# A change to a kernel

A Trainium2 kernel in raw Bass. Each change is traced through the code before it is run; then its result is given, and at the end why.

## The inputs

The reference program's inputs, by name, type and shape:

~~~text
x: float32 [2, 512, 512]
ctx_2048: float32 [2, 1024, 512]
mask_BxS2_bk0: bool [2, 1024]
L0_attn_wq: float32 [512, 2048]
L0_attn_wk: float32 [512, 512]
L0_attn_wv: float32 [512, 128]
L0_attn_wo: float32 [512, 512]
L0_ffn_Wg: float32 [2, 512, 8]
L0_ffn_bg: float32 [2, 8]
L0_ffn_Wup: float32 [6, 512, 256]
L0_ffn_bup: float32 [6, 256]
L0_ffn_Wsw: float32 [6, 256, 256]
L0_ffn_bsw: float32 [6, 256]
L0_ffn_Wdn: float32 [6, 256, 512]
L0_ffn_bdn: float32 [6, 512]
L0_ffn_Wsu: float32 [512, 512]
L0_ffn_bsu: float32 [512]
L0_ffn_Wsa: float32 [256, 256]
L0_ffn_bsa: float32 [256]
L0_ffn_Wsd: float32 [512, 512]
L0_ffn_bsd: float32 [512]
L1_attn_W_Q: float32 [16, 512, 128]
L1_attn_W_K: float32 [16, 512, 128]
L1_attn_W_V: float32 [16, 512, 128]
L1_attn_W_O: float32 [16, 128, 512]
L1_attn_b_Q: float32 [16, 128]
L1_attn_b_K: float32 [16, 128]
L1_attn_b_V: float32 [16, 128]
L1_attn_b_O: float32 [512]
L1_ffn_W1: float32 [7, 512, 512]
L1_ffn_Wg: float32 [7, 512, 512]
L1_ffn_W2: float32 [7, 512, 512]
L1_ffn_Ws1: float32 [512, 512]
L1_ffn_Wsg: float32 [512, 512]
L1_ffn_Ws2: float32 [512, 512]
L1_ffn_gate_w: float32 [512, 7]
L1_ffn_gate_b: float32 [7]
L1_ffn_biases: float32 [7]
~~~

## The kernel

This version passes the check below. Parts that the changes do not touch are left out, as marked.

~~~python
from contextlib import ExitStack
import numpy as np
import concourse.bass as bass
from concourse import mybir
ALU = mybir.AluOpType
ACT = mybir.ActivationFunctionType
AX = mybir.AxisListType
F32 = mybir.dt.float32
F16 = mybir.dt.float16
F32R = mybir.dt.float32r
BF16 = mybir.dt.bfloat16
U8 = mybir.dt.uint8
I32 = mybir.dt.int32
U32 = mybir.dt.uint32
P = 128
B, S, D = 2, 512, 512
NT = B * S // P
KD = D // P
QT = S // P
S2 = 1024
CT = S2 // P
H = 16
DQK = 128
KVH = 4
REP = H // KVH
DV = D // H
# ... lines 27 to 30 left out
TILES = 30
EPS = 1e-5
NEG = -2.0 ** 100
XS = 2.0 ** 5
WS = 2.0 ** 8
PS_ = 2.0 ** 10
# ... lines 37 to 39 left out
def need(engine, sem, value):
    if isinstance(value, int) and value <= 0:
        return
    engine.wait_ge(sem, value)
# ... lines 44 to 46 left out
def products(pe, out, a, b, start=True, stop=True):
    pe.matmul(out, a[0], b[0], start=start, stop=False, skip_group_check=True)
    pe.matmul(out, a[0], b[1], start=False, stop=False, skip_group_check=True)
    return pe.matmul(out, a[1], b[0], start=False, stop=stop, skip_group_check=True)
def plain(a):
    return a.bitcast(F32) if a.dtype == F32R else a
class Core:
    def __init__(self, nc, ctx, inputs, out):
        self.nc, self.ctx, self.inp, self.out = nc, ctx, inputs, out
        self.n = 0
        self.sems = []
        self.X = self.sb(ctx, "X", [P, NT, D], F32)
        self.XTh = self.sb(ctx, "XTh", [P, KD, B * S], F16)
        self.XTl = self.sb(ctx, "XTl", [P, KD, B * S], F16)
        self.ident = self.sb(ctx, "ident", [P, P], F32)
        self.identb = self.sb(ctx, "identb", [P, P], BF16)
        self.eps = self.sb(ctx, "eps", [P, 1], F32)
        self.PS = ctx.enter_context(nc.psum_tensor("PS", [P, 8, 512], F32))
# ... lines 65 to 67 left out
        self.values = (nc.dram_tensor("values_hi", [B, CT * P, H * (DV + 1)], F16, kind="Internal").ap(),
                       nc.dram_tensor("values_lo", [B, CT * P, D], F16, kind="Internal").ap())
        self.rows = nc.dram_tensor("rows", [B * S, D], F32, kind="Internal").ap()
        self.sums = nc.dram_tensor("sums", [B * S + P, D], F32, kind="Internal").ap()
# ... lines 72 to 78 left out
    def sem(self, ctx, name):
        self.n += 1
        if not self.sems:
            ctx.callback(self.free_sems)
        self.sems.append(self.nc.alloc_semaphore(f"{name}_{self.n}"))
        return self.sems[-1]
# ... lines 85 to 99 left out
class Norm:
    LATE = 3
    def __init__(self, c, ctx, ready, banks, to=None, norm=True, X=None, store=False):
        self.c, self.ready, self.banks, self.norm, self.to_dram = c, ready, banks, norm, store
        self.X = c.X if X is None else X
        self.XTh, self.XTl, self.scale = to or (c.XTh, c.XTl, XS)
# ... lines 106 to 120 left out
    def moments(self, dve, t):
        nc = self.c.nc
        dve.wait_ge(*self.ready(t))
        nc.vector.bn_stats(self.stats[:, t, :], self.X[:, t, :]).then_inc(self.stats_done, 1)
        dve.wait_ge(self.stats_done, t + 1)
        nc.vector.bn_aggr(self.mv[:, t, :], self.stats[:, t, :]).then_inc(self.mv_done, 1)
    def root(self, act, t):
        act.wait_ge(self.mv_done, t + 1)
        self.c.nc.scalar.activation(self.std[:, t:t + 1], self.mv[:, t, 1:2], ACT.Sqrt,
                                    bias=self.c.eps[:]).then_inc(self.std_done, 1)
    def factors(self, dve, t):
        nc = self.c.nc
        dve.wait_ge(self.std_done, t + 1)
        nc.vector.reciprocal(self.rstd[:, t:t + 1], self.std[:, t:t + 1]).then_inc(self.rstd_done, 1)
        dve.wait_ge(self.rstd_done, t + 1)
        nc.vector.scalar_tensor_tensor(out=self.shift[:, t:t + 1], in0=self.mv[:, t, 0:1], scalar=-1.0,
                                       in1=self.rstd[:, t:t + 1], op0=ALU.mult, op1=ALU.mult).then_inc(self.shift_done, 1)
    def normalize(self, act, t):
        act.wait_ge(self.shift_done, t + 1)
        self.c.nc.scalar.activation(self.X[:, t, :], self.X[:, t, :], ACT.Identity, bias=self.shift[:, t:t + 1],
                                    scale=self.rstd[:, t:t + 1]).then_inc(self.normed, 1)
    def bank(self, t):
        return self.c.PS[:, self.banks[t % len(self.banks)], :]
    def turn(self, pe, t):
# ... lines 145 to 153 left out
    def high(self, act, t):
        act.wait_ge(self.turned, t + 1)
        self.c.nc.scalar.activation(self.XTh[:, :, t * P:(t + 1) * P], self.bank(t).rearrange("p (k q) -> p k q", k=KD),
                                    ACT.Copy, scale=self.scale).then_inc(self.xt_hi, 1)
    def low(self, dve, t):
        part = (slice(None), slice(None), slice(t * P, (t + 1) * P))
        dve.wait_ge(self.xt_hi, t + 1)
        self.c.nc.vector.scalar_tensor_tensor(out=self.XTl[part], in0=self.bank(t).rearrange("p (k q) -> p k q", k=KD),
                                              scalar=self.scale, in1=plain(self.XTh[part]), op0=ALU.mult,
                                              op1=ALU.subtract).then_inc(self.xt_lo, 1)
    def dve_step(self, dve, t):
        if self.norm and t < NT:
            self.moments(dve, t)
        if self.norm and 1 <= t <= NT:
            self.factors(dve, t - 1)
        if not self.to_dram and 3 <= t < NT + 3:
            self.low(dve, t - 3)
    def act_step(self, act, t):
        if self.norm and t < NT:
            self.root(act, t)
        if self.norm and 1 <= t <= NT:
            self.normalize(act, t - 1)
        if not self.to_dram and 2 <= t < NT + 2:
            self.high(act, t - 2)
    def pe_step(self, pe, t):
        if not self.to_dram and 2 <= t < NT + 2:
            self.turn(pe, t - 2)
    def late(self, step, engine):
        for t in range(NT, NT + self.LATE):
            step(engine, t)
    def store(self, sp):
        if self.to_dram:
            y = self.c.out.rearrange("(t p) d -> p t d", p=P)
            for t in range(NT):
# ... lines 188 to 227 stand in the diff
        self.w32 = c.sb(ctx, "gate_w32", [P, KD, NE], F32)
        self.wh = c.sb(ctx, "gate_wh", [P, KD, NE], F32R)
        self.wl = c.sb(ctx, "gate_wl", [P, KD, NE], F32R)
        self.bb = c.sb(ctx, "gate_bias", [P, NE], F32)
        self.arrived = ctx.enter_context(c.nc.semaphore(f"gate_arrived_{c.n}"))
        self.parts = ctx.enter_context(c.nc.semaphore(f"gate_parts_{c.n}"))
    def load(self, sp):
        sp.dma_start(self.w32[:], self.wg.rearrange("(k p) n -> p k n", p=P)).then_inc(self.arrived, 16)
        sp.dma_start(self.bb[:], self.bias.partition_broadcast(P)).then_inc(self.arrived, 16)
    def split(self, dve):
        dve.wait_ge(self.arrived, 32)
        self.c.nc.vector.tensor_copy(self.wh[:], self.w32[:]).then_inc(self.parts, 1)
        dve.wait_ge(self.parts, 1)
        self.c.nc.vector.tensor_tensor(self.wl[:], self.w32[:], plain(self.wh[:]), ALU.subtract).then_inc(self.parts, 1)
class Gate:
# ... lines 243 to 246 left out
        self.XTh, self.XTl, _ = c.wide
# ... lines 248 to 258 left out
        self.gates = c.sem(ctx, "gates")
# ... lines 260 to 264 left out
    def logits(self, pe, r):
        of = self.inputs[r]
        pe.wait_ge(of.parts, 2)
        for b in range(B):
            for k in range(KD):
                tok = slice(b * S, (b + 1) * S)
# ... lines 271 to 273 left out
    def turn(self, pe, r):
        for b in range(B):
            pe.wait_ge(self.copied, B * r + b + 1)
            for q in range(QT):
                t = b * QT + q
                last = pe.transpose(self.c.PS[:, self.BANK, t * NE:(t + 1) * NE], self.gT[:, b, q * P:(q + 1) * P],
                                    self.c.ident[0:NE, 0:NE])
        last.then_inc(self.gates, 1)
# ... lines 282 to 326 left out
        self.before32, self.before, self.ones = sb("before32", [P, P + NT + 1]), sb("before", [P, P], BF16), sb("ones", [P, P], BF16)
        self.arrived = ctx.enter_context(c.nc.semaphore("route_arrived"))
        self.parts = ctx.enter_context(c.nc.semaphore("route_parts"))
    def load(self, sp):
        c = self.c
        sp.dma_start(self.w32[:], self.wg.rearrange("(k p) n -> p k n", p=P)).then_inc(self.arrived, 16)
        sp.dma_start(self.bb[:], self.bias.partition_broadcast(P)).then_inc(self.arrived, 16)
        sp.dma_start(self.sel_b[:], self.selection.partition_broadcast(P)).then_inc(self.arrived, 16)
        sp.dma_start(self.below[:], c.inp["c_below"].partition_broadcast(P)).then_inc(self.arrived, 16)
        sp.dma_start(self.small[:], c.inp["c_small"].partition_broadcast(P)).then_inc(self.arrived, 16)
        sp.dma_start(self.before32[:], c.inp["c_before"]).then_inc(self.arrived, 16)
# ... lines 338 to 357 left out
        self.small, self.before, self.ones = of.small, of.before, of.ones
        n = self.Q
        sb = lambda name, shape, dt=F32: c.sb(ctx, name, shape, dt)
        sem = lambda name: c.sem(ctx, name)
# ... lines 362 to 375 left out
        self.ft, self.first, self.eq7, self.bt = take([n, 8]), take([n, n]), take([n, n]), take([n, n])
# ... lines 377 to 384 left out
        self.low, self.tile = sb("low", [P, 3 * NT]), sb("tile", [P, 3 * NT])
# ... lines 386 to 391 left out
        self.ring, self.due = sb("ring", [1, TILES], I32), sb("due", [1, TILES], I32)
        self.products_done, self.copied, self.gates = sem("gate_products"), sem("gate_copied"), sem("gates")
# ... lines 394 to 466 left out
        each = lambda a: a[:].unsqueeze(1).broadcast_to([P, NT, n])
# ... lines 468 to 531 left out
        tiles = self.small[:, 8:8 + TILES].unsqueeze(1).broadcast_to([P, 3 * NT, TILES])
# ... lines 533 to 554 left out
        tiles = self.small[0:1, 8:8 + TILES].unsqueeze(2).broadcast_to([1, TILES, n])
# ... lines 556 to 575 left out
        high, low = self.shares[:, :, 0:TILES], self.shares[:, :, TILES:2 * TILES]
# ... lines 577 to 583 left out
def phase_ffn1(c, W, gate, **end):
    nc = c.nc
    ENTRIES = NE + 1
    LOADS = 3 * ENTRIES
    XR = 3
    with ExitStack() as ctx:
        sb = lambda name, shape, dt=F32: c.sb(ctx, name, shape, dt)
        sem = lambda name: c.sem(ctx, name)
        WB = sb("WB", [P, SLOTS, 6, KD, D], F16)
# ... lines 593 to 598 left out
        route = Router(c, ctx, gate, WB[:, 4].rearrange("p i k n -> p (i k n)").bitcast(F32))
# ... lines 600 to 606 left out
        x_in = [sem(f"x{i}_in") for i in range(XR)]
        x_turned, x_hi, x_lo = sem("x_turned"), sem("x_hi"), sem("x_lo")
        g_turned = sem("g_turned")
        shared_done, down_done, out_done = sem("shared_done"), sem("down_done"), sem("out_done")
        added = sem("added")
        norm = Norm(c, ctx, lambda t: (sums_in[t], 16) if t < QT else (added, t + 1), (0, 1), **end)
        block = ctx.enter_context(nc.Block())
# ... lines 614 to 923 left out
        self.stage, self.high, self.low = tensors[0:3], [tensors[3:6]], [tensors[6:9]]
# ... lines 925 to 934 left out
    def load(self, sp, n, e):
        for i in range(3):
            need(sp, self.w_lo, self.CH * (n - 1) + self.LAST[i])
            src = (self.dram[i][e].rearrange("(k p) n -> p k n", p=P) if isinstance(e, int) else
                   self.dram[i][bass.ds(e, 1)].rearrange("e (k p) n -> p (e k) n", p=P))
            sp.dma_start(self.stage[i][:], src).then_inc(self.w_in[i], 16)
# ... lines 941 to 954 left out
    XTh, XTl, _ = c.wide
# ... lines 956 to 959 left out
    N = ROUNDS * NE
# ... lines 961 to 976 left out
        gate = Gate(c, ctx, W, gates)
# ... lines 978 to 991 left out
        added = c.sem(ctx, "added")
        doubled = c.sem(ctx, "doubled")
        middle = Norm(c, ctx, lambda t: (added, NT * (NE - 1) + t + 1), (2, 3), X=Y, norm=False, to=c.wide)
        norm = Norm(c, ctx, lambda t: (added, NT * (N - 1) + t + 1), (0, 1), **end)
        block = ctx.enter_context(nc.Block())
# ... lines 997 to 1316 left out
class Attn1Front:
    GH = 4
    W = GH * DQK
# ... lines 1320 to 1325 left out
        self.stage, self.high, self.low = [v[0], qk[0], qk[1]], [v[1], qk[2], qk[4]], [v[2], qk[3], qk[5]]
        self.Vh, self.Vl, self.q32, self.Pr = weights.place([
            ("Vh", [P, NT, self.W], F16), ("Vl", [P, NT, self.W], F16), ("q32", [P, 2, 2, S], F32), ("Pr", [P, QT, S], F32)])
        self.tri32, self.triT32, self.bo = weights.place(
            [("tri32", [P, P], F32), ("triT32", [P, P], F32), ("bo", [P, D], F32)], 4 * (B * CT * D - 2 * P - D))
        sem = lambda name: ctx.enter_context(c.nc.semaphore(f"attn1_{name}"))
        self.w_in = [sem(f"w{i}_in") for i in range(4)]
        self.const_in, self.w_hi, self.w_lo = sem("const_in"), sem("w_hi"), sem("w_lo")
        self.v_done, self.v_hi, self.v_lo = sem("v_done"), sem("v_hi"), sem("v_lo")
# ... lines 1335 to 1362 left out
        tok = slice(t * P, (t + 1) * P)
# ... lines 1364 to 1383 left out
        KS, QS, Vh, Vl, self.tri, self.triT = Region(c, c.nc.sbuf_usable_end // 32 * 32 - size, size).place(names)
        self.KS, self.QS, self.Vh, self.Vl = [KS], [QS], [Vh], [Vl]
        sem = lambda name: ctx.enter_context(c.nc.semaphore(f"cross1_{name}"))
# ... lines 1387 to 1390 left out
        for n, part in enumerate((0, 1, 0)):
# ... lines 1392 to 1398 left out
        for n, part in enumerate((self.c.XTh, self.c.XTh, self.c.XTl)):
            sp.dma_start(self.QS[g][n * DV:(n + 1) * DV], part[rows, :, b * S:(b + 1) * S]).then_inc(self.stack_in[g], 16)
    def load_values(self, sp, b):
        for part, to in zip(self.c.values, (self.Vh[b][:].rearrange("p t h e -> p t (h e)"), self.Vl[b][:])):
            sp.dma_start(to, part[b].rearrange("(t p) n -> p t n", p=P)).then_inc(self.values_in[b], 16)
def phase_attn1(c, front, cross, **end):
# ... lines 1405 to 1409 left out
    SC = 1.0 / float(np.sqrt(DQK)) / (XS * XS)
    with ExitStack() as ctx:
        sb = lambda name, shape, dt: c.sb(ctx, name, shape, dt)
        sem = lambda name: c.sem(ctx, name)
# ... lines 1414 to 1417 left out
        Vh, Vl, q32, Pr = front.Vh, front.Vl, front.q32, front.Pr
        v_done, v_lo = front.v_done, front.v_lo
# ... lines 1420 to 1434 left out
        s_done, max_done, bias_done = sem("s_done"), sem("max_done"), sem("bias_done")
# ... lines 1436 to 1438 left out
        o_done, added = sem("o_done"), sem("added")
        norm = Norm(c, ctx, lambda t: (added, NT * (NG - 1) + t + 1), (2, 3), **end)
        block = ctx.enter_context(nc.Block())
        @block.sync
        def _(sp):
            def load(g):
                for i in range(4):
                    need(sp, w_lo, 4 * (g - 1) + i + 1)
                    front.load(sp, g, i)
# ... lines 1448 to 1458 left out
            def z_part(g, u, uu):
                hh, b = divmod(uu, B)
                to = slice(b * S, (b + 1) * S)
                pool.wait_ge(z_act, 2 * u + 2)
                nc.gpsimd.tensor_tensor(Zl[:, hh, to], z32[:, uu % 2, :], Zh[:, hh, to], ALU.subtract).then_inc(z_lo, 1)
# ... lines 1464 to 1498 left out
            def turn(u, half):
                for qt in (2 * half, 2 * half + 1):
                    pe.wait_ge(norm_done, QT * u + qt + 1)
                    need(pe, pt_lo, QT * u + qt - 1)
                    for kt in range(qt + 1):
                        last = pe.transpose(c.PS[:, 4 + qt % 2, kt * P:(kt + 1) * P], Pr[:, qt, kt * P:(kt + 1) * P],
                                            c.ident[:])
                    last.then_inc(t_done, 1)
# ... lines 1507 to 1670 left out
        def _(dve):
# ... lines 1672 to 1696 left out
            def normalize(u, uu, qt):
                i = (uu % 2) * QT + qt
                w = (qt + 1) * P
                dve.wait_ge(inv_done, QT * u + qt + 1)
                nc.vector.tensor_scalar(Pr[:, qt, 0:w], Pr[:, qt, 0:w], rinv[:, i:i + 1], None,
                                        ALU.mult).then_inc(norm_done, 1)
# ... lines 1703 to 1711 left out
            def turned(u, uu, qt):
                dve.wait_ge(pt_hi, QT * u + qt + 1)
                part = (slice(None), uu % 2, slice(0, qt + 1), slice(qt * P, (qt + 1) * P))
# ... lines 1715 to 1717 left out
            def body(g, more):
                first = isinstance(g, int) and g == 0
# ... lines 1720 to 1764 left out
            nc.vector.tensor_scalar(bq[:], bq[:], XS, None, ALU.mult).then_inc(const_done, 1)
# ... lines 1766 to 1769 left out
            norm.late(norm.dve_step, dve)
def phase_attn0(c, **end):
    nc = c.nc
    U = REP * B
    N = KVH * U
    SC = 1.0 / float(np.sqrt(DQK)) / (XS * XS)
    NS = 3
    HALF = DQK // 2
    VW = DV + 1
# ... lines 1779 to 1784 stand in the diff
    def turn_columns(j):
        first = SO0[TURNS[j][0]]
        return first, first + sum(SP0[qt] for qt in TURNS[j])
    def tiles(u):
        if not 0 <= u < N:
# ... lines 1790 to 1795 stand in the diff
        return g, b, hh
    with ExitStack() as ctx:
        sb = lambda name, shape, dt: c.sb(ctx, name, shape, dt)
        sem = lambda name: c.sem(ctx, name)
        wq32 = sb("wq32", [P, KD, REP * DQK], F32)
        wk32 = sb("wk32", [P, KD, DQK], F32)
        wv32 = sb("wv32", [P, KD, KVH * DV], F32)
        wo32 = sb("wo32", [P, KD, D], F32)
# ... lines 1804 to 1806 left out
        woh, wol = sb("woh", [P, KD, D], F16), sb("wol", [P, KD, D], F16)
        cos, sin = sb("cos", [P, S], F32), sb("sin", [P, S], F32)
        mask = sb("mask", [P, 9 * P], F32)
        Vh, Vl = sb("Vh", [P, NT, KVH, VW], F16), sb("Vl", [P, NT, KVH, VW], F16)
# ... lines 1811 to 1815 left out
        Z = sb("Z", [P, NT, D], F32)
        ZTh, ZTl = sb("ZTh", [P, KD, B * S], F16), sb("ZTl", [P, KD, B * S], F16)
# ... lines 1818 to 1820 left out
        wv_hi, wv_lo, wo_hi, wo_lo = sem("wv_hi"), sem("wv_lo"), sem("wo_hi"), sem("wo_lo")
        w_hi, w_lo = sem("w_hi"), sem("w_lo")
        v_done, v_hi, v_lo, ones_done = sem("v_done"), sem("v_hi"), sem("v_lo"), sem("ones_done")
        a_done, a_cos, a_half = sem("a_done"), sem("a_cos"), sem("a_half")
        r_sin, r_sum, r_hi, r_lo = sem("r_sin"), sem("r_sum"), sem("r_hi"), sem("r_lo")
        s_done, max_done, exp_done = sem("s_done"), sem("max_done"), sem("exp_done")
        t_done, pt_hi, pt_lo = sem("t_done"), sem("pt_hi"), sem("pt_lo")
        z_done, inv_done, z_out = sem("z_done"), sem("inv_done"), sem("z_out")
# ... lines 1829 to 1837 stand in the diff
        def _(sp):
            def load(g):
# ... lines 1840 to 1852 stand in the diff
            norm.store(sp)
        @block.gpsimd
        def _(pool):
            def rotate(n):
                q = n % 2
                pool.wait_ge(a_half, 2 * n + 2)
# ... lines 1859 to 1863 left out
            def low(n):
                g, b, hh = tile(n)
                u = KVH * B * g + REP * b + hh - 1
                hi, lo = (Kh[:, b, :], Kl[:, b, :]) if hh == 0 else (Qh[:, u % 2, :], Ql[:, u % 2, :])
                pool.wait_ge(r_hi, n + 1)
                nc.gpsimd.tensor_tensor(lo, r32[:, n % 2, :], hi, ALU.subtract).then_inc(r_lo, 1)
            nc.gpsimd.memset(zero[:], 0.0).then_inc(zeroed, 1)
            nc.gpsimd.memset(Vh[:, :, :, DV:VW], XS).then_inc(ones_done, 1)
# ... lines 1872 to 1880 stand in the diff
            def project(n, k):
                g, b, hh = tile(n)
                if k == 0:
                    pe.wait_ge(w_lo, (REP + 1) * g + hh + 1)
                    need(pe, a_half, 2 * (n - 1))
                last = products(pe, c.PS[:, n % 2, :], (wh[:, g, hh, k, :], wl[:, g, hh, k, :]),
                                (c.XTh[:, k, b * S:(b + 1) * S], c.XTl[:, k, b * S:(b + 1) * S]),
# ... lines 1888 to 1890 left out
            def scores(u, qt):
                b = u // REP % B
                if qt == 0:
                    pe.wait_ge(r_lo, tiles(u)[-1] + 1)
                need(pe, max_done, QT * u + qt + 1 - len(SCORE_BANKS))
                bank = score_bank(u, qt)
                tok = slice(qt * P, (qt + 1) * P)
# ... lines 1898 to 1902 left out
            def turn(u, j):
                pe.wait_ge(exp_done, QT * u + TURNS[j][-1] + 1)
                need(pe, pt_lo, NTU * u + j - 1)
                first, _ = turn_columns(j)
# ... lines 1907 to 1912 left out
            def values(u):
# ... lines 1914 to 1916 left out
                for qt in range(QT):
                    for i, kt in enumerate(KT0[qt]):
                        part = slice(SO0[qt] + i * P, SO0[qt] + (i + 1) * P)
                        last = products(pe, z_bank[:, qt, :], (PTh[:, u % 2, part], PTl[:, u % 2, part]),
                                        (Vh[:, b * QT + kt, g, :], Vl[:, b * QT + kt, g, :]),
                                        start=(i == 0), stop=(i == len(KT0[qt]) - 1))
                last.then_inc(z_done, 1)
# ... lines 1924 to 1980 stand in the diff
                act.wait_ge(a_cos, n + 1)
                need(act, r_sum, n - 1)
                for to, of in ((slice(0, HALF), slice(HALF, DQK)), (slice(HALF, DQK), slice(0, HALF))):
                    nc.scalar.activation(t2[to, n % 2, :], c.PS[of, n % 2, :], ACT.Copy, scale=1.0 / WS).then_inc(a_half, 1)
            def rotated(n):
                g, b, hh = tile(n)
                u = KVH * B * g + REP * b + max(hh - 1, 0)
                act.wait_ge(r_sum, n + 1)
                need(act, s_done, QT * (u - (REP if hh == 0 else 1)))
                nc.scalar.activation(Kh[:, b, :] if hh == 0 else Qh[:, u % 2, :], r32[:, n % 2, :], ACT.Copy).then_inc(r_hi, 1)
            def exp(u, qt):
                i = (u % 2) * QT + qt
                w = SP0[qt]
                act.wait_ge(max_done, QT * u + qt + 1)
                nc.scalar.activation(Pr[:, u % 2, qt, 0:w], Pr[:, u % 2, qt, 0:w], ACT.Exp, bias=nbias[:, i:i + 1],
                                     scale=-1.0).then_inc(exp_done, 1)
            def turned(u, j):
                act.wait_ge(t_done, NTU * u + j + 1)
                if j == 0:
                    need(act, z_done, u - 1)
# ... lines 2001 to 2035 stand in the diff
                if hh < 2:
                    dve.wait_ge(wk_in if hh == 0 else wq_in, 16 * (g + 1))
                src = wk32[:] if hh == 0 else wq32[:, :, (hh - 1) * DQK:hh * DQK]
                nc.vector.tensor_scalar(wh[:, g, hh], src, WS, None, ALU.mult).then_inc(w_hi, 1)
                dve.wait_ge(w_hi, (REP + 1) * g + hh + 1)
                nc.vector.scalar_tensor_tensor(out=wl[:, g, hh], in0=src, scalar=WS, in1=wh[:, g, hh],
                                               op0=ALU.mult, op1=ALU.subtract).then_inc(w_lo, 1)
# ... lines 2043 to 2047 left out
            def maximum(u, qt):
# ... lines 2049 to 2051 left out
                part = slice(SO0[qt], SO0[qt] + SP0[qt])
                nc.vector.tensor_tensor_reduce(out=Pr[:, u % 2, qt, 0:SP0[qt]], in0=score_bank(u, qt)[:, 0:SP0[qt]],
                                               in1=mask[:, part], scale=-SC, scalar=FAR, op0=ALU.add, op1=ALU.min,
                                               accum_out=nbias[:, i:i + 1]).then_inc(max_done, 1)
            def turned(u, j):
                dve.wait_ge(pt_hi, NTU * u + j + 1)
                first, last = turn_columns(j)
                nc.vector.scalar_tensor_tensor(
                    out=PTl[:, u % 2, first:last], in0=c.PS[:, 4 + (NTU * u + j) % 2, 0:last - first], scalar=PS_,
                    in1=PTh[:, u % 2, first:last], op0=ALU.mult, op1=ALU.subtract).then_inc(pt_lo, 1)
            def outputs(u):
                g, b, hh = u // U, u // REP % B, u % REP
                dve.wait_ge(z_done, u + 1)
                nc.vector.reciprocal(rinv[:, u % 2, :].unsqueeze(2), z_bank[:, :, DV:VW]).then_inc(inv_done, 1)
                dve.wait_ge(inv_done, u + 1)
                first = (REP * g + hh) * DV
                nc.vector.tensor_tensor(Z[:, b * QT:(b + 1) * QT, first:first + DV], z_bank[:, :, 0:DV],
                                        rinv[:, u % 2, :].unsqueeze(2).broadcast_to([P, QT, DV]), ALU.mult).then_inc(z_out, 1)
            def output_weights():
                dve.wait_ge(wo_in, 16)
                nc.vector.tensor_scalar(woh[:], wo32[:], WS, None, ALU.mult).then_inc(wo_hi, 1)
                dve.wait_ge(wo_hi, 1)
                nc.vector.scalar_tensor_tensor(out=wol[:], in0=wo32[:], scalar=WS, in1=woh[:],
                                               op0=ALU.mult, op1=ALU.subtract).then_inc(wo_lo, 1)
# ... lines 2076 to 2132 stand in the diff
    NC = B * CT
    with ExitStack() as ctx:
        sb = lambda name, shape, dt: c.sb(ctx, name, shape, dt)
        sem = lambda name: c.sem(ctx, name)
        C32 = weights.context
        Ch, Cl = sb("Ch", [P, NC, D], F16), sb("Cl", [P, NC, D], F16)
# ... lines 2139 to 2143 left out
        Vh = sb("Vh", [P, NC, H, DV + 1], F16)
# ... lines 2145 to 2148 left out
        c_in, m_in = [sem(f"c{i}_in") for i in range(NC // 2)], sem("m_in")
# ... lines 2150 to 2153 left out
        s_done, max_done, bias_done = sem("s_done"), sem("max_done"), sem("bias_done")
        exp_done, inv_done, val_done = sem("exp_done"), sem("inv_done"), sem("val_done")
        t_done, pt_hi, pt_lo = sem("t_done"), sem("pt_hi"), sem("pt_lo")
        z_done, added = sem("z_done"), sem("added")
        norm = Norm(c, ctx, lambda t: (added, t + 1), (0, 1, 2, 3), **end)
        block = ctx.enter_context(nc.Block())
# ... lines 2160 to 2165 left out
        def _(sp):
            tiles = c.inp["ctx"].rearrange("b (t p) d -> p (b t) d", p=P)
# ... lines 2168 to 2184 left out
        def _(pool):
            nc.gpsimd.memset(Vh[:, :, :, DV:], XS).then_inc(values_made, 1)
            for t in range(NC):
                pool.wait_ge(c_hi, t + 1)
                nc.gpsimd.tensor_copy(Vh[:, t, :, 0:DV], Ch[:, t, :].rearrange("p (h e) -> p h e", h=H)).then_inc(values_made, 1)
            weights.split_lo(pool, 0, 0)
# ... lines 2191 to 2343 left out
def phase_cross1(c, cross, **end):
    nc = c.nc
    SC = 1.0 / float(np.sqrt(DV)) / (XS * XS)
# ... lines 2347 to 2349 left out
    N = B * H
# ... lines 2351 to 2355 left out
    with ExitStack() as ctx:
        sb = lambda name, shape, dt: c.sb(ctx, name, shape, dt)
        sem = lambda name: c.sem(ctx, name)
# ... lines 2359 to 2364 left out
        KS, QS, Vh, Vl, tri, triT = cross.KS, cross.QS, cross.Vh, cross.Vl, cross.tri, cross.triT
# ... lines 2366 to 2372 left out
        s_done, max_done = sem("s_done"), sem("max_done")
# ... lines 2374 to 2377 left out
        inv_done, z_out, added = sem("inv_done"), sem("z_out"), sem("added")
        norm = Norm(c, ctx, lambda t: (added, H * (t // QT + 1)), (0, 1, 2, 3), **end)
        block = ctx.enter_context(nc.Block())
# ... lines 2381 to 2421 left out
            def add(n):
                b, h, _, _ = head(n)
                pool.wait_ge(z_out, n + 1)
                x = c.X[:, b * QT:(b + 1) * QT, h * DV:(h + 1) * DV]
                nc.gpsimd.tensor_tensor(x, x, z[:, n % 2], ALU.add).then_inc(added, 1)
# ... lines 2427 to 2522 left out
        def _(dve):
# ... lines 2524 to 2539 left out
            def output(n):
# ... lines 2541 to 2573 left out
def mixture_and_attention(c, W, cross):
    with ExitStack() as ctx:
        wide = c.region(ctx, "wide_or_projections", 8 * KD * B * S)
        c.wide = (*wide.place([(n, [P, KD, B * S], F32R) for n in ("XRh", "XRl")]), 1.0)
        weights = ExpertWeights(c, ctx)
        phase_cross0(c, weights, to=c.wide)
        sums = c.region(ctx, "sums_or_projections", 4 * NT * D)
        Y, = sums.place([("Y", [P, NT, D], F32)])
        front = Attn1Front(c, ctx, sums, wide, weights.region)
        phase_ffn0(c, W, weights, c.gates, Y, front)
        phase_attn1(c, front, cross)
def decoder(nc, inputs, out, phases):
    ctx = ExitStack()
    with ctx:
        c = Core(nc, ctx, inputs, out)
        W = c.sb(ctx, "W", [P, NT, NE], F32)
# ... lines 2590 to 2596 stand in the diff
    lambda c, W, cross: phase_attn0(c),
    mixture_and_attention,
    lambda c, W, cross: phase_cross1(c, cross),
    lambda c, W, cross: phase_ffn1(c, W, c.route, store=True),
# ... lines 2601 to 2621 left out
def laid_out(v):
    v = {k: np.asarray(a) for k, a in v.items()}
    def by_tile(b):
        return b.reshape(NE, E0 // P, P).transpose(2, 0, 1)
    n = NE - 2
    twice = lambda a: np.stack([a, a])
# ... lines 2628 to 2633 stand in the diff
        "attn0_wk": halved(v["L0_attn_wk"].reshape(D, KVH, DQK)).transpose(1, 0, 2),
        "attn0_wv": v["L0_attn_wv"],
# ... lines 2636 to 2638 left out
        "ffn0_Wup": np.concatenate([v["L0_ffn_Wup"], v["L0_ffn_Wsu"].reshape(D, 2, E0).transpose(1, 0, 2)]),
        "ffn0_Wsw": np.concatenate([v["L0_ffn_Wsw"], twice(v["L0_ffn_Wsa"])]),
        "ffn0_Wdn": np.concatenate([v["L0_ffn_Wdn"], v["L0_ffn_Wsd"].reshape(2, E0, D)]),
# ... lines 2642 to 2654 left out
def kernel(**inputs):
# ... lines 2656 to 2659 left out
    dram = {
        k: nc.dram_tensor(f"in_{k}", a.shape, mybir.dt.from_np(a.dtype), kind="ExternalInput").ap()
# ... lines 2662 to 2667 left out
~~~

## The check

Each version is built for the chip and then run in the instruction-level simulator with its race detector on. The run must end, and the outputs must be finite and agree with the reference within bounds. A version can fail by a data race, a semaphore race, a deadlock, NaN or inf, wrong values, a read of memory that it has not written, or a refusal by the build. The simulator fills memory that was never written with NaN and refuses most reads of bytes that still belong to an earlier tile.

## Change 1, to the kernel above

~~~diff
--- before.py
+++ after.py
@@ -188,40 +188,6 @@
                 sp.wait_ge(self.normed, t + 1)
                 sp.dma_start(y[:, t, :], self.X[:, t, :]).then_inc(self.stored, 16)
             sp.wait_ge(self.stored, 16 * NT)
-def phase_load(c, route):
-    nc = c.nc
-    with ExitStack() as ctx:
-        x_in = [c.sem(ctx, f"x{t}_in") for t in range(NT)]
-        ident_in = c.sem(ctx, "ident_in")
-        norm = Norm(c, ctx, lambda t: (x_in[t], 16), (0, 1, 2, 3), norm=False)
-        block = ctx.enter_context(nc.Block())
-        @block.sync
-        def _(sp):
-            sp.dma_start(c.ident[:], c.inp["c_ident"]).then_inc(ident_in, 16)
-            for t in range(NT):
-                sp.dma_start(c.X[:, t, :], c.inp["x"][t * P:(t + 1) * P, :]).then_inc(x_in[t], 16)
-            route.load(sp)
-            for gate in c.gates:
-                gate.load(sp)
-        @block.tensor
-        def _(pe):
-            pe.wait_ge(ident_in, 16)
-            for t in range(NT + norm.LATE):
-                norm.pe_step(pe, t)
-        @block.scalar
-        def _(act):
-            for t in range(NT + norm.LATE):
-                norm.act_step(act, t)
-        @block.vector
-        def _(dve):
-            nc.vector.memset(c.eps[:], EPS)
-            dve.wait_ge(ident_in, 16)
-            nc.vector.tensor_copy(c.identb[:], c.ident[:])
-            for t in range(NT + norm.LATE):
-                norm.dve_step(dve, t)
-            route.split(dve)
-            for gate in c.gates:
-                gate.split(dve)
 class GateInput:
     def __init__(self, c, ctx, wg, bias):
         self.c, self.wg, self.bias = c, wg, bias
@@ -1779,6 +1745,7 @@
     FAR = 3.0e38
     TURNS = [(0, 1), (2,), (3,)]
     NTU = len(TURNS)
+    ADD_AT = [(N - 2, 3), (N - 1, 0), (N - 1, 3)]
     TURN_OF = (0, 0, 1, 2)
     SCORE_BANKS = (2, 3, 7)
     Z_BANK = 6
@@ -1790,6 +1757,20 @@
             return []
         first = u + u // REP + (1 if u % REP else 0)
         return [first, first + 1] if u % REP == 0 else [first]
+    def made(u):
+        if u <= 0:
+            return tiles(u)
+        return tiles(u)[-1:] + (tiles(u + 1)[:1] if u % REP == REP - 1 else [])
+    MADE_AT = (QT - 1, 2, 1, 0, 0)
+    KEPT_AT = (2, 1, 0, 0, 0)
+    def made_at(u, qt):
+        return [n for n in made(u) if MADE_AT[n % (REP + 1)] == qt]
+    def kept_at(u, qt):
+        return [n for n in made(u) if KEPT_AT[n % (REP + 1)] == qt]
+    def steps(u):
+        first = (REP + 1) * u + 4 * KD
+        due = [divmod(i, KD) for i in range(first, first + REP + 1) if i < KD * N * (REP + 1) // REP]
+        return [due[0:1], due[1:2], due[2:3], due[3:]]
     def tile(n):
         g, tl = divmod(n, (REP + 1) * B)
         b, hh = divmod(tl, REP + 1)
@@ -1829,9 +1810,17 @@
         zt_done, zt_hi, zt_lo = sem("zt_done"), sem("zt_hi"), sem("zt_lo")
         o_done, added = sem("o_done"), sem("added")
         zeroed, rows_cleared = sem("zeroed"), sem("rows_cleared")
+        xt_in, x_parts, x_hi = [sem(f"xt{i}_in") for i in range(QT)], sem("x_parts"), sem("x_hi")
+        x_in, ident_in, ident_done = sem("x_in"), sem("ident_in"), sem("ident_done")
+        xT = c.X[:].rearrange("p t d -> p (t d)").rearrange("p (k t) -> p k t", k=KD)
+        PIECE = B * S // QT
         norm = Norm(c, ctx, lambda t: (added, t + 1), (4, 5), **end)
         block = ctx.enter_context(nc.Block())
         z_bank = c.PS[:, Z_BANK, 0:QT * VW].rearrange("p (q e) -> p q e", q=QT)
+        def z_turn_bank(t):
+            return 0 if t < QT else 2 + t % 2
+        def output_bank(t):
+            return 1 if t < QT else t % 2
         def score_bank(u, qt):
             return c.PS[:, SCORE_BANKS[(QT * u + qt) % len(SCORE_BANKS)], :]
         @block.sync
@@ -1840,13 +1829,26 @@
                 need(sp, w_lo, (REP + 1) * g)
                 sp.dma_start(wk32[:], c.inp["attn0_wk"][g].rearrange("(k p) n -> p k n", p=P)).then_inc(wk_in, 16)
                 sp.dma_start(wq32[:], c.inp["attn0_wq"][g].rearrange("(k p) n -> p k n", p=P)).then_inc(wq_in, 16)
+            def turned_input(i):
+                part = slice(i * PIECE, (i + 1) * PIECE)
+                sp.dma_start(xT[:, :, part], c.inp["xT"][:, part].rearrange("(k p) t -> p k t", p=P)).then_inc(xt_in[i], 16)
+            turned_input(0)
             sp.dma_start(wv32[:], c.inp["attn0_wv"].rearrange("(k p) n -> p k n", p=P)).then_inc(wv_in, 16)
+            turned_input(1)
             load(0)
             for to, name in ((cos, "c_cos"), (sin, "c_sin"), (mask, "c_mask0")):
                 sp.dma_start(to[:], c.inp[name]).then_inc(const_in, 16)
+            sp.dma_start(c.ident[:], c.inp["c_ident"]).then_inc(ident_in, 16)
+            turned_input(2)
+            turned_input(3)
+            c.route.load(sp)
+            for gate in c.gates:
+                gate.load(sp)
             sp.dma_start(wo32[:], c.inp["attn0_wo"].rearrange("(k p) n -> p k n", p=P)).then_inc(wo_in, 16)
             sp.wait_ge(zeroed, 1)
             sp.dma_start(c.sums[B * S:], zero[:]).then_inc(rows_cleared, 16)
+            sp.wait_ge(x_parts, QT)
+            sp.dma_start(c.X[:], c.inp["x"].rearrange("(t p) d -> p t d", p=P)).then_inc(x_in, 16)
             for g in range(1, KVH):
                 load(g)
             sp.wait_ge(rows_cleared, 16)
@@ -1872,9 +1874,9 @@
             nc.gpsimd.memset(Vl[:, :, :, DV:VW], 0.0).then_inc(ones_done, 1)
             pool.wait_ge(const_in, 48)
             for u in range(-2, N):
-                for n in tiles(u + 1):
+                for n in made(u + 1):
                     low(n)
-                for n in tiles(u + 2):
+                for n in made(u + 2):
                     rotate(n)
         @block.tensor
         def _(pe):
@@ -1924,57 +1926,72 @@
             def turn_z(t):
                 if t == 0:
                     pe.wait_ge(z_out, N - REP)
-                    pe.wait_ge(max_done, QT * N)
+                    pe.wait_ge(a_half, 2 * N * (REP + 1) // REP)
                 if t == QT:
                     pe.wait_ge(z_out, N)
-                need(pe, zt_lo, t - 1)
+                    pe.wait_ge(max_done, QT * N)
+                need(pe, zt_lo, t if t < QT else t - 1)
                 for k in range(KD):
-                    last = pe.transpose(c.PS[:, 2 + t % 2, k * P:(k + 1) * P], Z[:, t, k * P:(k + 1) * P], c.ident[:])
+                    last = pe.transpose(c.PS[:, z_turn_bank(t), k * P:(k + 1) * P], Z[:, t, k * P:(k + 1) * P], c.ident[:])
                 last.then_inc(zt_done, 1)
             def output(t):
                 pe.wait_ge(zt_lo, t + 1)
-                need(pe, added, t - 1)
+                need(pe, added, t if t < QT else t - 1)
                 for k in range(KD):
                     tok = slice(t * P, (t + 1) * P)
-                    last = products(pe, c.PS[:, t % 2, :], (ZTh[:, k, tok], ZTl[:, k, tok]), (woh[:, k, :], wol[:, k, :]),
+                    last = products(pe, c.PS[:, output_bank(t), :], (ZTh[:, k, tok], ZTl[:, k, tok]), (woh[:, k, :], wol[:, k, :]),
                                     start=(k == 0), stop=(k == KD - 1))
                 last.then_inc(o_done, 1)
-            pe.wait_ge(wv_lo, 1)
-            for t in range(NT):
+            def value_tile(t):
+                pe.wait_ge(x_parts, t * P // PIECE + 1)
                 need(pe, v_lo, t - 3)
                 for k in range(KD):
                     tok = slice(t * P, (t + 1) * P)
                     last = products(pe, c.PS[:, 4 + t % 4, 0:KVH * DV], (c.XTh[:, k, tok], c.XTl[:, k, tok]),
                                     (wvh[:, k, :], wvl[:, k, :]), start=(k == 0), stop=(k == KD - 1))
                 last.then_inc(v_done, 1)
-            for n in tiles(0) + tiles(1) + tiles(2):
+            def whole(n):
                 for k in range(KD):
                     project(n, k)
+            pe.wait_ge(wv_lo, 1)
+            for t in range(QT):
+                value_tile(t)
+            for n in range(3):
+                whole(n)
+            for t in range(QT, NT):
+                value_tile(t)
+            whole(3)
             pe.wait_ge(v_lo, NT)
+            pe.wait_ge(ident_in, 16)
             pe.wait_ge(ones_done, 2)
             for u in range(N):
-                chunks = [(n, k) for n in tiles(u + 3) for k in range(KD)]
-                each = len(chunks) // QT
                 for qt in range(QT):
                     scores(u, qt)
                     if u > 0 and qt < NTU:
                         turn(u - 1, qt)
-                    for n, k in chunks[each * qt:each * (qt + 1)]:
+                    for n, k in steps(u)[qt]:
                         project(n, k)
-                if u > 0:
-                    values(u - 1)
+                    if qt == 0 and u > 1:
+                        values(u - 2)
+                    if u >= N - 2:
+                        t = 2 * (u - N + 2) + qt % 2
+                        (turn_z if qt < 2 else output)(t)
+            values(N - 2)
             for j in range(NTU):
                 turn(N - 1, j)
-            turn_z(0)
-            turn_z(1)
             values(N - 1)
             pe.wait_ge(wo_lo, 1)
-            for t in range(NT):
+            for t in (QT, QT + 1):
+                turn_z(t)
+            for t in range(2):
+                norm.turn(pe, t)
+            for t in range(QT, NT):
                 output(t)
                 if t + 2 < NT:
                     turn_z(t + 2)
-                norm.pe_step(pe, t)
-            norm.late(norm.pe_step, pe)
+                norm.turn(pe, t - 2)
+            for t in range(NT - 2, NT):
+                norm.turn(pe, t)
         @block.scalar
         def _(act):
             def halves(n):
@@ -2001,35 +2018,63 @@
                 first, last = turn_columns(j)
                 nc.scalar.activation(PTh[:, u % 2, first:last], c.PS[:, 4 + (NTU * u + j) % 2, 0:last - first],
                                      ACT.Copy, scale=PS_).then_inc(pt_hi, 1)
-            act.wait_ge(ones_done, 2)
-            for t in range(NT):
+            def turned_input(i):
+                part = (slice(None), slice(None), slice(i * PIECE, (i + 1) * PIECE))
+                act.wait_ge(xt_in[i], 16)
+                nc.scalar.activation(c.XTh[part], xT[part], ACT.Copy, scale=XS).then_inc(x_hi, 1)
+            def value_part(t):
                 act.wait_ge(v_done, t + 1)
                 nc.scalar.activation(Vh[:, t, :, 0:DV], c.PS[:, 4 + t % 4, 0:KVH * DV].rearrange("p (g e) -> p g e", g=KVH),
                                      ACT.Copy, scale=1.0 / WS).then_inc(v_hi, 1)
-            for u in range(2):
-                for n in tiles(u):
-                    halves(n)
-                for n in tiles(u) if u == 0 else ():
-                    rotated(n)
+            def z_part(t):
+                act.wait_ge(zt_done, t + 1)
+                nc.scalar.activation(ZTh[:, :, t * P:(t + 1) * P], c.PS[:, z_turn_bank(t), :].rearrange("p (k q) -> p k q", k=KD),
+                                     ACT.Copy, scale=XS).then_inc(zt_hi, 1)
+            turned_input(0)
+            turned_input(1)
+            act.wait_ge(ones_done, 2)
+            for t in range(QT):
+                value_part(t)
+            for n in range(2):
+                halves(n)
+            turned_input(2)
+            turned_input(3)
+            for n in range(2):
+                rotated(n)
+            halves(2)
+            for t in range(QT, NT):
+                value_part(t)
             for u in range(N):
                 for qt in range(QT):
                     exp(u, qt)
-                    for n in tiles(u + 1) if qt == 0 else ():
+                    for n in kept_at(u + 1, qt):
                         rotated(n)
                     if u > 0 and qt < NTU:
                         turned(u - 1, qt)
-                    for n in tiles(u + 2) if qt == 0 else ():
+                    for n in made_at(u + 2, qt):
                         halves(n)
+                    if u >= N - 2 and qt < 2:
+                        z_part(2 * (u - N + 2) + qt)
+            norm.root(act, 0)
+            norm.root(act, 1)
             for j in range(NTU):
                 turned(N - 1, j)
-            for t in range(NT):
-                act.wait_ge(zt_done, t + 1)
-                nc.scalar.activation(ZTh[:, :, t * P:(t + 1) * P], c.PS[:, 2 + t % 2, :].rearrange("p (k q) -> p k q", k=KD),
-                                     ACT.Copy, scale=XS).then_inc(zt_hi, 1)
-                if t >= 2:
-                    norm.act_step(act, t - 2)
-            for t in range(NT - 2, NT + norm.LATE):
-                norm.act_step(act, t)
+            for t in range(QT):
+                norm.normalize(act, t)
+                if t + 2 < QT:
+                    norm.root(act, t + 2)
+            for t in (QT, QT + 1):
+                z_part(t)
+            for t in range(2):
+                norm.high(act, t)
+            for t in range(QT, NT):
+                norm.root(act, t)
+                if t + 2 < NT:
+                    z_part(t + 2)
+                norm.high(act, t - 2)
+                norm.normalize(act, t)
+            for t in range(NT - 2, NT):
+                norm.high(act, t)
         @block.vector
         def _(dve):
             def weights(g, hh):
@@ -2076,57 +2121,94 @@
             def z_part(t):
                 part = (slice(None), slice(None), slice(t * P, (t + 1) * P))
                 dve.wait_ge(zt_hi, t + 1)
-                nc.vector.scalar_tensor_tensor(out=ZTl[part], in0=c.PS[:, 2 + t % 2, :].rearrange("p (k q) -> p k q", k=KD),
+                nc.vector.scalar_tensor_tensor(out=ZTl[part], in0=c.PS[:, z_turn_bank(t), :].rearrange("p (k q) -> p k q", k=KD),
                                                scalar=XS, in1=ZTh[part], op0=ALU.mult, op1=ALU.subtract).then_inc(zt_lo, 1)
+            def turned_input(i):
+                part = (slice(None), slice(None), slice(i * PIECE, (i + 1) * PIECE))
+                dve.wait_ge(x_hi, i + 1)
+                nc.vector.scalar_tensor_tensor(out=c.XTl[part], in0=xT[part], scalar=XS, in1=c.XTh[part],
+                                               op0=ALU.mult, op1=ALU.subtract).then_inc(x_parts, 1)
+            def value_part(t):
+                dve.wait_ge(v_hi, t + 1)
+                nc.vector.scalar_tensor_tensor(out=Vl[:, t, :, 0:DV],
+                                               in0=c.PS[:, 4 + t % 4, 0:KVH * DV].rearrange("p (g e) -> p g e", g=KVH),
+                                               scalar=1.0 / WS, in1=Vh[:, t, :, 0:DV], op0=ALU.mult,
+                                               op1=ALU.subtract).then_inc(v_lo, 1)
+            def add(t):
+                dve.wait_ge(o_done, t + 1)
+                if t == 0:
+                    dve.wait_ge(x_in, 16)
+                nc.vector.scalar_tensor_tensor(out=c.X[:, t, :], in0=c.PS[:, output_bank(t), :], scalar=1.0 / (XS * WS),
+                                               in1=c.X[:, t, :], op0=ALU.mult, op1=ALU.add).then_inc(added, 1)
+                norm.moments(dve, t)
+            nc.vector.memset(c.eps[:], EPS)
+            turned_input(0)
             dve.wait_ge(wv_in, 16)
             nc.vector.tensor_scalar(wvh[:], wv32[:], WS, None, ALU.mult).then_inc(wv_hi, 1)
             dve.wait_ge(wv_hi, 1)
             nc.vector.scalar_tensor_tensor(out=wvl[:], in0=wv32[:], scalar=WS, in1=wvh[:],
                                            op0=ALU.mult, op1=ALU.subtract).then_inc(wv_lo, 1)
+            turned_input(1)
             weights(0, 0)
             dve.wait_ge(ones_done, 2)
-            for t in range(NT):
-                dve.wait_ge(v_hi, t + 1)
-                nc.vector.scalar_tensor_tensor(out=Vl[:, t, :, 0:DV],
-                                               in0=c.PS[:, 4 + t % 4, 0:KVH * DV].rearrange("p (g e) -> p g e", g=KVH),
-                                               scalar=1.0 / WS, in1=Vh[:, t, :, 0:DV], op0=ALU.mult,
-                                               op1=ALU.subtract).then_inc(v_lo, 1)
-                if t == 3:
-                    weights(0, 1)
+            for t in range(QT):
+                value_part(t)
+            weights(0, 1)
             dve.wait_ge(const_in, 48)
             cosines(0)
             weights(0, 2)
             cosines(1)
+            turned_input(2)
+            turned_input(3)
             weights(0, 3)
             cosines(2)
+            for t in range(QT, NT):
+                value_part(t)
             weights(0, 4)
+            dve.wait_ge(ident_in, 16)
+            nc.vector.tensor_copy(c.identb[:], c.ident[:]).then_inc(ident_done, 1)
             for u in range(N):
                 for qt in range(QT):
                     maximum(u, qt)
                     if u > 0 and qt > 0:
                         turned(u - 1, qt - 1)
-                    for n in tiles(u + 2) if qt == 0 else ():
+                    for n in made_at(u + 2, qt):
                         cosines(n)
-                    if u > 1 and qt == 0:
+                    if u > 1 and qt == 1:
                         outputs(u - 2)
+                    if u >= N - 2 and qt in (1, 2):
+                        z_part(2 * (u - N + 2) + qt - 1)
+                    if (u, qt) in ADD_AT:
+                        add(ADD_AT.index((u, qt)))
                 for hh in {1: (0,), 2: (1,), 3: (2,), 4: (3,), 5: (4,)}.get(u % U, ()) if u < N - U else ():
                     weights(u // U + 1, hh)
-                if u == N - 3:
+                if u == 0:
+                    c.route.split(dve)
+                    for gate in c.gates:
+                        gate.split(dve)
+                if u == N - 4:
                     output_weights()
+            norm.factors(dve, 0)
+            norm.factors(dve, 1)
+            outputs(N - 2)
             for j in range(NTU):
                 turned(N - 1, j)
-            outputs(N - 2)
-            z_part(0)
-            z_part(1)
+            add(QT - 1)
             outputs(N - 1)
-            for t in range(NT):
+            for t in (2, 3):
+                norm.factors(dve, t)
+            for t in (QT, QT + 1):
+                z_part(t)
+            for t in range(2):
+                norm.low(dve, t)
+            for t in range(QT, NT):
+                add(t)
                 if t + 2 < NT:
                     z_part(t + 2)
-                dve.wait_ge(o_done, t + 1)
-                nc.vector.scalar_tensor_tensor(out=c.X[:, t, :], in0=c.PS[:, t % 2, :], scalar=1.0 / (XS * WS),
-                                               in1=c.X[:, t, :], op0=ALU.mult, op1=ALU.add).then_inc(added, 1)
-                norm.dve_step(dve, t)
-            norm.late(norm.dve_step, dve)
+                norm.factors(dve, t)
+                norm.low(dve, t - 2)
+            for t in range(NT - 2, NT):
+                norm.low(dve, t)
 def phase_cross0(c, weights, **end):
     nc = c.nc
     SC = 1.0 / float(np.sqrt(D)) / (XS * XS)
@@ -2590,7 +2672,6 @@
         c.route = RouterInput(c, ctx, c.inp["gate1_w"], c.inp["gate1_b"], c.inp["gate1_sel"])
         c.gates = [GateInput(c, ctx, c.inp[f"gate0_w{r}"], c.inp[f"gate0_b{r}"]) for r in range(2)]
         cross = Cross1Front(c, ctx)
-        phase_load(c, c.route)
         for p in phases:
             p(c, W, cross)
 PHASES = [
@@ -2628,6 +2709,7 @@
     halved = lambda a: np.concatenate([a[..., 0::2], a[..., 1::2]], -1)
     out = {
         "x": v["x"].reshape(B * S, D),
+        "xT": v["x"].reshape(B * S, D).T,
         "ctx": v["ctx_2048"],
         "mask": np.ascontiguousarray(v["mask_BxS2_bk0"]).view(np.int32),
         "attn0_wq": halved(v["L0_attn_wq"].reshape(D, KVH, REP, DQK)).reshape(D, KVH, REP * DQK).transpose(1, 0, 2),
~~~

### Trace

1. The hunks, in order.
 - `phase_load` goes: it loaded `ident`, `X`, the gates and the route, set `eps` and `identb`, and made `XTh/XTl` by PE transposes.
 - New `ADD_AT`, `made`, `MADE_AT`, `KEPT_AT`, `made_at`, `kept_at`, `steps`.
 - New semaphores; `xT` is a view of `c.X`; `z_turn_bank` and `output_bank`.
 - SP loads `xT` in four pieces, `ident`, route and gates, and `X` after `x_parts`.
 - Pool follows `made`.
 - PE: value tiles split, `steps`, `values(u - 2)`, and the first half of the output projection inside u = 30, 31.
 - ACT and DVE follow; tail reordered.
 - The call to `phase_load` goes; `"xT"` is added to the inputs.

2. Tile lists. N = 32, REP = 4, so there are 40 tiles. `tiles(0)=[0,1]`, `tiles(3)=[4]`, `tiles(4)=[5,6]`, `tiles(31)=[39]`. `made(0)=[0,1]`, `made(1)=[2]`, `made(3)=[4,5]`, `made(4)=[6]`, `made(7)=[9,10]`, `made(31)=[39]`, `made(32)=made(33)=[]`. Every tile appears once. ACT and DVE do 0, 1, 2 up front and `made_at(u + 2)` from 3; `rotated` does 0, 1, then 2 onward. Counts agree with the monotone waits.

3. `steps(u)`: u=0 gives i = 16..20: (4,0), (4,1), (4,2), then (4,3),(5,0). u=1 gives (5,1), (5,2), (5,3), (6,0),(6,1). u=28 gives (39,0..3), and i=160 is cut. `whole(0..3)` covers the rest. Does a bank in 0/1 get reused early? `need(pe, a_half, 2 * (n - 1))` stands. (5,0) at u=0 qt3 needs 8: `halves(3)`, ACT u=0 qt0. (7,0) at u=2 qt2 needs 12: `halves(5)`, ACT u=1 qt3, whose last product is PE u=1 qt2. (8,0) at u=3 qt1 needs `halves(6)`, ACT u=2 qt2. (10,0) at u=4 qt3 needs `halves(8)`, ACT u=4 qt0, after (8,3) at u=3 qt3. The pattern repeats each four u, so no cycle here.

4. Weights. Tile 10 needs `w_lo` 6 at u=4: `weights(1, 0)` runs after u=1. Tile 14 starts at i=56, u=8; `weights(1, 4)` runs after u=5. SP `load(1)` now sits behind `x_parts` 4, produced before the DVE loop. Closed.

5. Keeping K and Q. `rotated(5)` at ACT u=2 qt2 needs `r_sum` 6: Pool u=1 does low(3), rotate(4), rotate(5), with `a_half` 12 from ACT u=1 qt3. Pool u=2 does low(4), low(5), rotate(6); low(5) gets `r_hi` 6 at ACT u=2 qt2. `scores(3,0)` needs `r_lo` 5, met by low(4). `scores(4,0)` needs 7: low(6) after `rotated(6)`, ACT u=3 qt1, whose `s_done` need is 12. `rotated(10)` at u=6 writes K of batch 0 and needs `s_done` 16, the last reader of the old K. `rotated(39)` at u=30 needs 120, met. No overwrite.

6. Prologue. ACT casts `xT` pieces and DVE subtracts: `dve.wait_ge(x_hi, i + 1)`. `value_tile(t)` waits `x_parts` 1,1,2,2,3,3,4,4 (PIECE = 256). Tiles 0..4 read batch 0 only, so `x_parts` 2 suffices for `whole(0..3)`; tile 5 comes after `value_tile(7)`. Could ACT, DVE and PE lock? DVE needs `x_hi` 3 after `cosines(1)`; ACT gives it after `halves(1)`, which needs `a_cos` 2, already given. `whole(2)` needs `w_lo` 3, placed between `cosines(0)` and `cosines(1)`, and `a_half` 2. `cosines(2)` needs `whole(2)`. `value_tile(4)` needs `x_parts` 3 and `v_lo` 1. `whole(3)` needs `w_lo` 4, before `cosines(2)`. All progress.

7. Aliasing of `c.X`. `sp.wait_ge(x_parts, QT)` precedes the DMA of `x`; DVE's four subtractions follow ACT's four reads through `x_hi`. All `xt_in` writes precede. `add(0)` waits `x_in` 16. Closed by those two waits.

8. `values(u - 2)` at u qt0 is one step later than before. PTh slot: ACT `turned(u', 0)` needs `z_done` u'-1, so `values(u'-2)` is finished; at u = u'+1 that product ran in PE step u' qt0. `outputs(u - 2)` moved to qt1 and waits `z_done` u-1, given at qt0. The head of `values` is left out; on its evident inputs, `pt_lo` of u-2 comes from DVE u-1 qt3 and the previous `z_out` from DVE u-1 qt1, both earlier.

9. Early output projection. `turn_z(0)` at u=30 waits `z_out` 28 (DVE u=29 qt1, covering batch 0 of the last group) and `a_half` 320//4 = 80, an integer, given at ACT u=29 qt0. So bank 0 is free, and bank 1 too.
 - `turn_z(1)`, qt1: `zt_lo` 1 from DVE `z_part(0)` at qt1, after `maximum(30,1)`, whose `scores(30,1)` is issued before `turn_z(1)`.
 - `output(0)`, qt2: `zt_lo` 1. `output(1)`, qt3: `zt_lo` 2 (DVE qt2), `added` 1 from `add(0)` at (30,3), after `scores(30,3)`.
 - u=31: `turn_z(2)` needs 2; `turn_z(3)` needs 3, DVE qt1; `output(2)` needs `added` 2, `add(1)` at (31,0); `output(3)` needs `added` 3, `add(2)` at (31,3), and `zt_lo` 4 from qt2.
 No cycle.

10. Is `woh/wol` ordered? `pe.wait_ge(wo_lo, 1)` now stands after four outputs. `output(0)` waits `zt_lo` 1, raised by a DVE instruction in u=30, while `output_weights()` is issued at the end of u=28. The Trainium skill's PSUM page calls VectorE's queue strict FIFO and says engine-attached updates fire on completion. With dozens of DVE operations between, many held by waits, the bytes are written; the order is carried by VectorE's own sequence. The same reasoning covers `memset(c.eps[:], EPS)`, with no increment, read by ACT after `mv_done`. A detector stricter than FIFO completion remains a residual risk.

11. Tail. PE: `values(30)` wants `outputs(29)`, DVE u=31 qt1. DVE then does factors 0, 1 (ACT roots 0, 1 come first), `outputs(30)`, `turned(31)`, `add(3)`, `outputs(31)`, factors 2, 3. ACT interleaves normalize 0, root 2, normalize 1, root 3, then 2 and 3; root 3 needs `add(3)`, ahead of factors 2. `turn_z(4)` waits `z_out` 32 and `max_done` 128, freeing banks 2 and 3. `output(4)` uses bank 0, last read under `zt_lo` 4, and waits 5; `output(5)` uses bank 1 with `added` 4; outputs 6 and 7 wait 5 and 6. For t=4: DVE add 4, z_part 6, factors 4, low 2; ACT root 4, z_part 6, high 2, normalize 4; PE output 4, turn_z 6, norm turn 2. Each wait is met by an earlier entry. At t=7, norm turn 5 wants normed 6, given at t=5. Banks 4 and 5 were freed by DVE's `turned(31, j)`, whose `pt_lo` the P products of `values(31)` need first; the body of `Norm.turn` is left out.

12. Replacement of `phase_load`. `ident`: `pe.wait_ge(ident_in, 16)` before the first transpose. `identb` is made here for later phases. Route and gates are loaded by SP before its waits and split after u=0; later users wait `parts`. `xT` is (512, 1024) with matching rearrangement, and `XTh = XS * x` as before. The operands are ordinary SBUF ones; no buffer is added.

13. Weighing. No wait lacks a producer and no buffer is reused before its last reader. The riskiest access is `output(0)` reading `wol` at u=30, closed by `pe.wait_ge(zt_lo, t + 1)` through VectorE's FIFO completion. The forecast is a pass, with a race report there or at `eps` as the alternative.

Verdict before the run: it passes the check (chance of passing: 82 in 100).

### Result

The version passed the check. It also gave the right result on a Trainium2 chip.

## Why change 1 passed

A near version deadlocked:

~~~text
DeadlockException: Deadlock detected!
simulate(): machine quiescent with 30 timeline(s) still parked — deadlock:
  core 0 I-3021: parked on SemWait { wait: SyncWait { sync_type: semaphore, id: 153, ant_name: Some("added_98"), wait_mode: sem_ge_imm, wait_value: Some(1), wait_reg: None }, receive_overhead_ns: 29 }
  core 0 I-4095: parked on SemWait { wait: SyncWait { sync_type: semaphore, id: 141, ant_name: Some("max_done_86"), wait_mode: sem_ge_imm, wait_value: Some(125), wait_reg: None }, receive_overhead_ns: 8 }
[cut]
~~~

From that version to this one:

~~~diff
--- before.py
+++ after.py
@@ -1746,4 +1746,5 @@
     TURNS = [(0, 1), (2,), (3,)]
     NTU = len(TURNS)
+    ADD_AT = [(N - 2, 3), (N - 1, 0), (N - 1, 3)]
     TURN_OF = (0, 0, 1, 2)
     SCORE_BANKS = (2, 3, 7)
@@ -2178,6 +2179,6 @@
                     if u >= N - 2 and qt in (1, 2):
                         z_part(2 * (u - N + 2) + qt - 1)
-                    if u == N - 1 and qt < 2:
-                        add(qt)
+                    if (u, qt) in ADD_AT:
+                        add(ADD_AT.index((u, qt)))
                 for hh in {1: (0,), 2: (1,), 3: (2,), 4: (3,), 5: (4,)}.get(u % U, ()) if u < N - U else ():
                     weights(u // U + 1, hh)
@@ -2193,6 +2194,5 @@
             for j in range(NTU):
                 turned(N - 1, j)
-            for t in (2, 3):
-                add(t)
+            add(QT - 1)
             outputs(N - 1)
             for t in (2, 3):
~~~

The place most easily broken is the early output projection. PE runs `scores(u, qt)` before `output(t)` on one in-order queue, and `need(pe, added, t if t < QT else t - 1)` makes `output(1)`, at u=30 qt=3, wait for `added` 1.

In the near version `add(0)` stood on DVE at u=31 qt=0, behind `maximum(31, 0)`. That needs `scores(31, 0)`, which PE issues after `output(1)`: a cycle. The message fits: a wait on `added_98` for 1 (likely PE in `output(1)`) and one on `max_done_86` for 125, which is 4·31+0+1 (likely ACT in `exp(31, 0)`). The message names no engine.

`ADD_AT = [(N - 2, 3), (N - 1, 0), (N - 1, 3)]` moves `add(0)` to (30, 3). In that step it follows `maximum(30, 3)` and `turned(29, 2)`, and the PE work that feeds them, `scores(30, 3)` and `turn(29, 2)`, precedes `output(1)`. By the code a second cycle lay behind the first: `output(3)` at (31, 3) needs `added` 3, while the near `add(2)` came after `turned(N - 1, j)`, fed by PE work after `output(3)`. This was not run on its own; the third entry and `add(QT - 1)` remove it. The deciding rule, that each engine blocks in its own order, is seen in the code and the message.

The trace in hindsight. The forecast was right. Step 9 decided it: it places `output(1)`, "`added` 1 from `add(0)` at (30,3), after `scores(30,3)`", and gives `add(1)` and `add(2)` their places. Of these waits the near version broke that of `output(1)` and, by the code, that of `output(3)`; its `add(1)` at (31, 1) would still have come in time for `output(2)`.

Step 10 is false in "dozens of DVE operations between": from `output_weights()` to `z_part(0)` the printed code gives 14 (nine in u=29, five in u=30) plus the left-out body of `cosines`. The order by DVE's own sequence does not need that count.

Step 13 names `wol` as riskiest; the near run broke at `added` instead. The pass settles the race doubt about `wol` and `eps` for the checker. Steps 8 and 11 rested on the left-out head of `values` and body of `Norm.turn`.

To carry over. When output steps are moved into a loop whose engines block in program order, check for each wait that its producer on the other engine does not stand behind an instruction fed by work the waiting engine issues later.
